# A change to a kernel

A Trainium2 kernel in raw Bass. Each change is traced through the code before it is run; then its result is given, and at the end why.

## The inputs

From the reference program:

~~~python
kernel_name = 'mk_flamingo_gated_d2_seqx_r4_1506d0'
~~~

The reference program's inputs, by name, type and shape:

~~~text
x: float32 [8, 256, 1024]
ctx_4096: float32 [8, 256, 1024]
g_xattn: float32 [2]
g_ffn: float32 [2]
L0_ffn_gate_w: float32 [16, 1024]
L0_ffn_u: float32 [1792, 1024]
L0_ffn_g: float32 [1792, 1024]
L0_ffn_d: float32 [1024, 1792]
L1_xattn_Wq: float32 [1024, 1024]
L1_xattn_bq: float32 [1024]
L1_xattn_Wk: float32 [1024, 1024]
L1_xattn_bk: float32 [1024]
L1_ffn_w_gate: float32 [512, 1024]
L1_ffn_s_wgate: float32 [512]
L1_ffn_w_up: float32 [512, 1024]
L1_ffn_s_wup: float32 [512]
L1_ffn_w_down: float32 [1024, 512]
L1_ffn_s_wdown: float32 [1024]
L1_ffn_inv_gate: float32 [1024]
L1_ffn_inv_up: float32 [1024]
L1_ffn_inv_inter: float32 [512]
~~~

## The kernel

This version passes the check below. Parts that the changes do not touch are left out, as marked.

~~~python
from contextlib import ExitStack, contextmanager
import numpy as np
import concourse.bass as bass
from concourse import mybir
from concourse.alu_op_type import AluOpType as ALU
F32 = mybir.dt.float32
F32R = mybir.dt.float32r
BF16 = mybir.dt.bfloat16
I32 = mybir.dt.int32
U32 = mybir.dt.uint32
ACT = mybir.ActivationFunctionType
AX_X = mybir.AxisListType.X
P = 128
B, L, D = 8, 256, 1024
TILES = B * L // P
KD = D // P
EPS = 1e-5
# ... lines 18 to 21 left out
def phase_semaphores(nc, reuse=False):
    held = []
    def take(name):
        held.append(nc.alloc_semaphore(name=name))
# ... lines 26 to 30 left out
def split_product(pe, out, a, b, first=True, last=True):
# ... lines 32 to 34 left out
def full_product(pe, out, a, b, first=True, last=True):
    return pe.matmul(out, a, b, start=first, stop=last)
def at_least(eng, sem, n):
    if not isinstance(n, int) or n > 0:
        eng.wait_ge(sem, n)
def column(vector, i):
    return vector[i:i + 1].rearrange("(a b) -> a b", a=1).partition_broadcast(P).rearrange("p a b -> p (a b)")
def fourier_tables():
    w = np.pi / L
    p = np.arange(P)[:, None].astype(np.float64)
    k = np.arange(P)[None, :].astype(np.float64)
    sign = (-1.0) ** np.arange(P)
    def kinds(at):
        return np.stack([np.cos(2 * k * w * at), np.sin(2 * k * w * at), np.cos((2 * k + 1) * w * at), np.sin((2 * k + 1) * w * at)], 1)
    middle = p - (L - 1) / 2
    rows = kinds(middle)
    rows[:, 1, 0] = np.sin(np.pi * middle[:, 0])
    last = np.zeros((3, P, P))
    last[0, 0, 0] = L
    last[1, 0] = -2 * rows[:, 2].sum(0)
    last[2, 0] = sign
    lags = kinds(p)
    lags[:, 1, 0] = 0
    lags[0, 1, 0] = 1
    lags[0, 3] = -sign
    found = np.concatenate([P + np.arange(P), (P - np.arange(P)) % P])[None, :]
    angle = 2 * np.pi * p * found / L
# ... lines 62 to 75 stand in the diff
def lag_attention(nc, x, ctx, gate, tables, Wk, Wk_home, X, scales_after, produced):
    C = 512
    with ExitStack() as ctx_:
        def sb(name, shape, dt=F32):
            return ctx_.enter_context(nc.sbuf_tensor("la_" + name, shape, dt))
        held = ctx_.enter_context(phase_semaphores(nc, reuse=True))
        def sem(name):
            return held("la_" + name)
        bank = [ctx_.enter_context(nc.psum_tensor(f"la_bank{i}", [P, 512], F32)) for i in range(8)]
# ... lines 85 to 91 stand in the diff
        wt = sb("wt", [P, 4, L])
        rest = sb("rest", [P, L])
        top = sb("top", [P, 4, 16])
        neg_max = sb("neg_max", [P, 4])
        spare = sb("spare", [P, 1])
        nextv = sb("nextv", [P, 8])
        wsum = sb("wsum", [P, 4])
        wrec = sb("wrec", [P, 4])
        wT = sb("wT", [P, 2, C])
        oprod = sb("oprod", [P, 4, C])
        osum = sb("osum", [P, 4, C])
        v_less = sb("v_less", [P, 2, C])
# ... lines 104 to 111 stand in the diff
        def table(kind_off, n):
            return tab[:, kind_off:kind_off + n]
        def rows_t(kind):
            return table(ROWS_AT + kind * P, P)
        def last_t(kind):
            return tab[0:1, LAST_AT + kind * P:LAST_AT + (kind + 1) * P]
        def lags_t(kind):
# ... lines 119 to 131 stand in the diff
        scales_after.signal_with(sem)
        x_in = sem("x_in")
        v_in = [sem(f"v_in{h}") for h in range(2)]
        block = ctx_.enter_context(nc.Block())
        U = 2 * B
        halfsl = lambda h: slice(h * C, (h + 1) * C)
        def steps(eng, step):
            def one(u, b, h):
# ... lines 140 to 144 left out
            for u in range(-2, 2):
                one(u, u // 2, u % 2)
            with eng.Fori(1, B - 2) as b:
                one(2 * b, b, 0)
                one(2 * b + 1, b, 1)
# ... lines 150 to 152 left out
        def _(sp):
            def load_x(b):
                at_least(sp, x_in, 16 * b)
                sp.dma_start(X[:, bass.ds(2 * b, 2), :], x[bass.ds(b, 1)].rearrange("o (j p) d -> p (o j) d", p=P)).then_inc(x_in, 16)
# ... lines 157 to 162 left out
            sp.dma_start(tab[:, 0:LAGS_AT], tables[:, 0:LAGS_AT]).then_inc(s["tab_in"], 16)
            sp.dma_start(graw[:], column(gate, 0)).then_inc(s["gate_in"], 16)
            load_v(1, 0, 1)
            sp.dma_start(tab[:, LAGS_AT:], tables[:, LAGS_AT:]).then_inc(s["tab_rest"], 16)
            load_x(1)
            load_x(2)
            def fill(tile):
                sp.dma_start(produced[bass.ds(tile * P, P), :], zeros[:]).then_inc(s["filled"], 16)
# ... lines 171 to 186 left out
        def _(pool):
            pool.memset(ident[:], 1.0).then_inc(s["pchain"], 1)
            pool.wait_ge(s["pchain"], 1)
            pool.affine_select(out=ident[:], in_=ident[:], compare_op=ALU.is_equal, fill=0.0, base=0,
                               pattern=[[-1, P]], channel_multiplier=1).then_inc(s["consts"], 1)
            pool.memset(no_first[:], 1.0).then_inc(s["pchain"], 1)
            pool.wait_ge(s["pchain"], 2)
            pool.memset(no_first[0:1, :], 0.0).then_inc(s["consts"], 1)
# ... lines 195 to 198 left out
            def v_halves(u, b, h):
                pool.wait_ge(v_in[h], 16 * (b + 1))
                pool.tensor_tensor(v_less[:, h, :], v_raw[:, h, 0, :], v_raw[:, h, 1, :], ALU.subtract).then_inc(s["v_fold"], 1)
                pool.tensor_tensor(v_raw[:, h, 0, :], v_raw[:, h, 0, :], v_raw[:, h, 1, :], ALU.add).then_inc(s["v_fold"], 1)
            def q_halves(u):
                pool.wait_ge(s["q_ready"], 2 * u + 2)
                pool.tensor_tensor(q_less[:], q_n[:, 0, :], q_n[:, 1, :], ALU.subtract).then_inc(s["q_fold"], 1)
                pool.tensor_tensor(q_n[:, 0, :], q_n[:, 0, :], q_n[:, 1, :], ALU.add).then_inc(s["q_fold"], 1)
            def w_halves(u, g):
                pool.wait_ge(s["wdone"], 4 * u + 2 * g + 2)
                two = slice(2 * g, 2 * g + 2)
                a, b = wt[:, two, 1:P], wt[:, two, P + 1:L]
                pool.tensor_tensor(w_less[:, two, 1:P], a, b, ALU.subtract).then_inc(s["w_fold"], 1)
                pool.tensor_copy(w_less[:, two, 0:1], wt[:, two, P:P + 1]).then_inc(s["w_fold"], 1)
                pool.tensor_tensor(a, a, b, ALU.add).then_inc(s["w_fold"], 1)
            def c_sums(u):
                at_least(pool, s["prods"], 4 * u + 2)
                at_least(pool, s["corr_pe"], 2 * u)
                pool.tensor_tensor(cs[:, 0, :], prod[:, 0, :], prod[:, 1, :], ALU.add).then_inc(s["sums"], 1)
                at_least(pool, s["prods"], 4 * u + 4)
                pool.tensor_tensor(cs[:, 1, :], prod[:, 2, :], prod[:, 3, :], ALU.subtract).then_inc(s["sums"], 1)
            def o_sum(u, i):
                at_least(pool, s["out_pe"], u)
                at_least(pool, s["oprods"], 8 * u + 2 * i + 2)
                a = 2 * (i % 2)
                pool.tensor_tensor(osum[:, i, :], oprod[:, a, :], oprod[:, a + 1, :],
                                   ALU.add if i % 2 == 0 else ALU.subtract).then_inc(s["osums"], 1)
            def step(on, due):
                before, now, after, next2 = on(-1), on(0), on(1), on(2)
                if next2:
                    v_halves(*next2)
                if before:
                    for i in range(4):
                        o_sum(before[0], i)
                if after:
# ... lines 234 to 242 stand in the diff
                    norm.on_pool(pool, due)
            steps(pool, step)
        @block.scalar
        def _(act):
            act.wait_ge(s["gate_in"], 16)
            act.activation(tg[:], graw[:], ACT.Tanh).then_inc(s["tgd"], 1)
            act.wait_ge(s["consts"], 2)
            def normalise(u, b, h, j):
                at_least(act, s["spec_q"], u)
                tile = 2 * b + j
                xs = X[:, bass.ds(tile, 1), halfsl(h)]
# ... lines 254 to 272 stand in the diff
                act.activation(corr[:, 2 * g:2 * g + 2, :].rearrange("p a l -> p (a l)"), bank[2 + g][:],
                               ACT.Copy).then_inc(s["corr_sb"], 1)
            def exponent(u, c):
                at_least(act, s["maxed"], 4 * u + c + 1)
                at_least(act, s["wtr"], u)
                act.activation(wt[:, c, :], corr[:, c, :], ACT.Exp, bias=neg_max[:, c:c + 1]).then_inc(s["exed"], 1)
            def share(u, c):
                act.wait_ge(s["wrec"], 4 * u + c + 1)
                act.activation(wt[:, c, :], wt[:, c, :], ACT.Identity, scale=wrec[:, c:c + 1]).then_inc(s["wdone"], 1)
            def weights_out(u):
                for j in range(2):
                    at_least(act, s["wtr"], u + 1)
                    at_least(act, s["wspec"], u)
                    act.activation(wT[:, j, :], bank[6 + j][:], ACT.Copy).then_inc(s["wt_ready"], 1)
            def step(on, due):
                now, after, next2 = on(0), on(1), on(2)
# ... lines 289 to 313 stand in the diff
            steps(act, step)
        @block.vector
        def _(dve):
            n = [0]
            def link(ins):
                n[0] += 1
                ins.then_inc(s["dchain"], 1)
# ... lines 321 to 333 stand in the diff
                        return dve.memset(spare[:], 0.0)
                    w = wt[:, c, :]
                    if part == 0:
                        at_least(dve, s["exed"], 4 * u + c + 1)
                        count("top_chain", dve.scalar_tensor_tensor(out=w, in0=rest[:], scalar=LOWEST, in1=w, op0=ALU.is_equal,
                                                                    op1=ALU.mult, accum_out=wsum[:, c:c + 1]))
                    else:
                        dve.reciprocal(wrec[:, c:c + 1], wsum[:, c:c + 1]).then_inc(s["wrec"], 1)
                for c in range(4):
# ... lines 343 to 346 left out
                    count("top_chain", dve.max(top[:, c, 0:8], corr[:, c, :]))
                    reached("top_chain")
                    dve.tensor_scalar(neg_max[:, c:c + 1], top[:, c, 0:1], -1.0, None, ALU.mult).then_inc(s["maxed"], 1)
                    count("top_chain", dve.match_replace(rest[:], top[:, c, 0:8], corr[:, c, :], LOWEST))
                    reached("top_chain")
# ... lines 352 to 354 left out
                    count("top_chain", dve.tensor_copy(nextv[:, 0:TOPK - 8], top[:, c, 8:TOPK]))
                    reached("top_chain")
                    dve.memset(spare[:], 0.0)
# ... lines 358 to 360 left out
                reached("top_chain")
                finish(3, 1)
            counted = {}
            PER_UNIT = {"top_chain": 20, "wdone2": 4}
# ... lines 365 to 368 left out
                at_least(dve, s[name], counted[name] + counted["base " + name])
            def o_products(u, h):
                at_least(dve, s["wspec"], u + 1)
                at_least(dve, s["v_ev2"], u + 1)
                pairs = (((0, 4), (2, 5)), ((2, 4), (1, 5)), ((3, 6), (4, 7)), ((4, 6), (3, 7)))
# ... lines 374 to 393 stand in the diff
                top_lags(u, between)
                assert all(counted[name] == each for name, each in PER_UNIT.items()), counted
            def step(on, due):
                before, now, after = on(-1), on(0), on(1)
                def output_spectra():
                    if before:
                        o_products(before[0], before[2])
                    if after:
                        c_products(after[0], after[2])
                if now:
                    lags(now[0], output_spectra)
                else:
                    output_spectra()
                if before:
                    add(*before)
# ... lines 409 to 422 stand in the diff
            pe.wait_ge(s["tab_in"], 16)
            pe.wait_ge(s["consts"], 1)
            def spectra(u, b, h):
                more, less, last = v_raw[:, h, 0, :], v_less[:, h, :], v_raw[0:1, h, 1, :]
                at_least(pe, s["v_fold"], 2 * u + 2)
                at_least(pe, s["corr_sb"], 2 * u)
                full_product(pe, bank[2][:], rows_t(0), more, True, False)
                full_product(pe, bank[2][:], last_t(0), last, False, True)
                full_product(pe, bank[3][:], rows_t(1), less).then_inc(s["spec_v1"], 1)
                at_least(pe, s["q_fold"], 2 * u + 2)
                at_least(pe, s["prods"], 4 * u)
                full_product(pe, bank[0][:], rows_t(0), q_n[:, 0, :])
                full_product(pe, bank[1][:], rows_t(1), q_less[:]).then_inc(s["spec_q"], 1)
                at_least(pe, s["v_ev1"], u + 1)
                full_product(pe, bank[2][:], rows_t(2), more, True, False)
                full_product(pe, bank[2][:], last_t(1), last, False, True)
                full_product(pe, bank[3][:], rows_t(3), less).then_inc(s["spec_v2"], 1)
            def correlate(u):
                at_least(pe, s["sums"], 2 * u + 2)
                at_least(pe, s["v_ev2"], u + 1)
                for c in range(4):
                    cols = slice(c * P, (c + 1) * P)
                    o = bank[2 + c // 2][:, (c % 2) * L:(c % 2 + 1) * L]
                    for i in range(2):
                        m = full_product(pe, o, cs[:, i, cols], lag_t(i), i == 0, i == 1)
                    if c % 2:
                        m.then_inc(s["corr_pe"], 1)
            def turn_weights(u):
                at_least(pe, s["w_fold"], 6 * u + 6)
                at_least(pe, s["oprods"], 8 * u)
# ... lines 453 to 456 left out
            def weight_spectra(u):
                more, less, first = wT[:, 0, :], wT[:, 1, :], wT[0:1, 1, :]
                at_least(pe, s["wt_ready"], 2 * u + 2)
                at_least(pe, s["added"], u)
                full_product(pe, bank[4][:], lags_t(0), more, True, False)
                full_product(pe, bank[4][:], last_t(2), first, False, True)
                full_product(pe, bank[5][:], lags_t(1), less, True, False)
                full_product(pe, bank[5][:], sign_t, more, False, True)
# ... lines 465 to 473 stand in the diff
                if after:
                    spectra(*after)
                if before:
                    positions(before[0])
                if after:
                    if isinstance(after[0], int) and after[0] == 0:
                        pe.wait_ge(s["tab_rest"], 16)
                    correlate(after[0])
                if now:
                    turn_weights(now[0])
                    weight_spectra(now[0])
            steps(pe, step)
EXPERTS, INTER = 16, 112
UP_COLS = 2 * INTER
# ... lines 488 to 540 stand in the diff
    return buffer[:, n // 2, (n % 2) * 512:(n % 2 + 1) * 512]
def merged_product(pe, out, W, n):
    for k in range(KD):
        last = pe.matmul(out, W[1][:, k, (n // 2) * P:(n // 2 + 1) * P], W[0][:, k, (n % 2) * 512:(n % 2 + 1) * 512],
                         start=(k == 0), stop=(k == KD - 1))
    return last
def route(nc, gate_wT, X, norm, normal, token_of, token, place, slots, weights, first_tile, Wq, W, M32, bq, bk,
          shift, key_bias, constant):
    with ExitStack() as ctx:
        def sb(name, shape, dt=F32):
            return ctx.enter_context(nc.sbuf_tensor("rt_" + name, shape, dt))
        held = ctx.enter_context(phase_semaphores(nc))
        def sem(name):
            return held("rt_" + name)
        RING = 4
        bank = [ctx.enter_context(nc.psum_tensor(f"rt_bank{i}", [P, 512], F32)) for i in range(8)]
# ... lines 557 to 560 left out
        before = sb("before", [P, P])
# ... lines 562 to 584 left out
        s = {n: sem(n) for n in names}
        stored = [sem(f"stored{i}") for i in range(RING)]
        block = ctx.enter_context(nc.Block())
        @block.sync
        def _(sp):
            sp.dma_start(gw[:], gate_wT.rearrange("(k p) e -> p k e", p=P)).then_inc(s["gw_in"], 16)
            sp.dma_start(b_raw[:, 0, :], bq).then_inc(s["b_in"], 16)
            sp.dma_start(b_raw[:, 1, :], bk).then_inc(s["b_in"], 16)
# ... lines 593 to 602 left out
        def _(pool):
            pool.memset(ones[:], 1.0).then_inc(s["one"], 1)
            pool.wait_ge(s["one"], 1)
# ... lines 606 to 611 left out
            pool.iota(token[:], pattern=[[P, TILES]], base=0, channel_multiplier=1).then_inc(s["one"], 1)
# ... lines 613 to 615 left out
        def _(act):
            def normalise(t):
# ... lines 618 to 620 left out
                act.activation(xn[:, t % RING, :], X[:, t, :], ACT.Identity, scale=norm.scale[:, t:t + 1],
                               bias=norm.shift[:, t:t + 1]).then_inc(s["xn_ready"], 1)
            normalise(0)
            normalise(1)
            for t in range(TILES):
# ... lines 626 to 630 left out
                act.activation(xnT[t % 2][:, 0:4, :].rearrange("p a b -> p (a b)"), bank[2 * (t % 2)][:], ACT.Copy).then_inc(s["xnT_act"], 1)
            act.wait_ge(s["gap_ready"], 1)
            act.activation(gap[:], gap[:], ACT.Exp).then_inc(s["ex_ready"], 1)
            for n in range(EARLY):
                act.wait_ge(s["m_pe"], n + 1)
                act.activation(merged_part(M32, n), bank[n % 4][:], ACT.Copy).then_inc(s["m_out"], 1)
            act.wait_ge(s["key_sum"], 1)
            for c in (0, 2):
                act.activation(key_bias[:, :, c], key_sum[:], ACT.Copy).then_inc(s["key_hi"], 1)
        @block.vector
        def _(dve):
            dve.memset(key_bias[:, :, 3].bitcast(F32), 0.0)
            dve.wait_ge(s["b_in"], 32)
            dve.tensor_tensor(bb[:], b_raw[:, 0, :], b_raw[:, 1, :], ALU.mult).then_inc(s["dot"], 1)
            dve.wait_ge(s["dot"], 1)
            dve.tensor_reduce(b_sum[:], bb[:], AX_X, ALU.add).then_inc(s["dot"], 1)
            def weigh(v, k):
                w, factor, total = W[v][:, k, :], b_raw[:, v, k:k + 1], by_bias[:, v, :]
                if k == 0:
                    made = dve.tensor_scalar(total, w, factor, None, ALU.mult)
                else:
                    dve.wait_ge(s["by_bias"], KD * v + k)
                    made = dve.scalar_tensor_tensor(out=total, in0=w, scalar=factor, in1=total, op0=ALU.mult, op1=ALU.add)
                made.then_inc(s["by_bias"], 1)
# ... lines 655 to 662 left out
            def link(ins):
                nonlocal n
                n += 1
                ins.then_inc(s["chain"], 1)
                dve.wait_ge(s["chain"], n)
            dve.wait_ge(s["logits"], TILES)
            link(dve.tensor_copy(logit[:].rearrange("p t e -> p (t e)"), bank[4][:, 0:TILES * EXPERTS]))
            for t in range(TILES):
                last = dve.max(top[:, t, :], logit[:, t, :])
            link(last)
            for t in range(TILES):
                last = dve.max_index(top_at[:, t, :], top[:, t, :], logit[:, t, :])
# ... lines 675 to 679 left out
            for k in range(2):
                last = dve.tensor_tensor(is_k[k][:], experts, chosen[:, :, k].unsqueeze(2).broadcast_to([P, TILES, EXPERTS]),
                                         ALU.is_equal)
            link(last)
            dve.tensor_tensor(both[:], is_k[0][:], is_k[1][:], ALU.add).then_inc(s["chain"], 1)
# ... lines 685 to 713 left out
            dve.tensor_tensor(place[:], place[:], place_tile[:], ALU.add).then_inc(s["placed"], 1)
# ... lines 715 to 724 left out
        def _(pe):
# ... lines 726 to 767 left out
def experts(nc, gate_up, down, normal, token_of, token, place, produced, first_tile, W, M32):
    with ExitStack() as ctx:
        held = ctx.enter_context(phase_semaphores(nc))
        def sb(name, shape, dt=F32):
            return ctx.enter_context(nc.sbuf_tensor("ex_" + name, shape, dt))
        def sem(name):
            return held("ex_" + name)
        bank = [ctx.enter_context(nc.psum_tensor(f"ex_bank{i}", [P, 512], F32)) for i in range(8)]
# ... lines 776 to 782 left out
        spare = sb("spare", [P, 1], I32)
# ... lines 784 to 798 left out
        def _(sp):
# ... lines 800 to 818 left out
        def _(pool):
# ... lines 820 to 846 left out
        def _(act):
# ... lines 848 to 870 left out
        def _(dve):
# ... lines 872 to 887 left out
        def _(pe):
# ... lines 889 to 923 left out
def context_attention(nc, produced, slots, weights, ffn_gate, features, features_T, M32, M, shift, key_bias, constant, gate, X,
                      after):
    with ExitStack() as ctx:
        def sb(name, shape, dt=F32):
            return ctx.enter_context(nc.sbuf_tensor("xa_" + name, shape, dt))
# ... lines 929 to 931 left out
        def sem(name):
            return held("xa_" + name)
        bank = [ctx.enter_context(nc.psum_tensor(f"xa_bank{i}", [P, 512], F32)) for i in range(8)]
        norm = BatchScale(nc, ctx, "ln")
        norm.signal_with(sem)
        after.signal_with(sem)
        got = [sb(f"got{i}", [P, D]) for i in range(2)]
        gates = sb("gates", [P, 3])
        tg_ffn, tg, half_constant = gates[:, 0:1], gates[:, 1:2], gates[0:2, 2:3]
        row_gate = weights[:].rearrange("p t k -> p (t k)")
        small_u = sb("small_u", [P, 4], U32)
        at = [small_u[:, i:i + 1] for i in range(2)]
        spare, nought = (small_u[:, i:i + 1] for i in (2, 3))
# ... lines 945 to 955 left out
        small = sb("small", [P, 4, 2])
# ... lines 957 to 959 left out
        s = {n: sem(n) for n in names}
        arrived = [sem(f"arrived{i}") for i in range(2)]
# ... lines 962 to 973 left out
        def _(sp):
            sp.dma_start(tg, column(gate, 1)).then_inc(s["gate_in"], 16)
            sp.dma_start(tg_ffn, column(ffn_gate, 0)).then_inc(s["gate_in"], 16)
            def step(b, before, now, more, two):
                if now:
                    at_least(sp, s["s_pe"], KD * b)
                    sp.dma_start(fT[:], features_T[bass.ds(b, 1)].rearrange("o (k p) t -> p (o k) t", p=P)).then_inc(s["fT_in"], 16)
                    at_least(sp, s["out_pe"], 4 * b)
                    sp.dma_start(f[:], features[bass.ds(b, 1)].rearrange("o (j p) d -> p (o j) d", p=P)).then_inc(s["f_in"], 16)
            batches(sp, step)
        @block.gpsimd
        def _(pool):
            pool.memset(nought, 0).then_inc(s["nought"], 1)
            pool.wait_ge(s["nought"], 1)
            def gather(b, i):
                n = 4 * b + i
                at_least(pool, s["combined"], n - 1)
                pool.tensor_tensor(at[i % 2], slots[:].rearrange("p t k -> p (t k)")[:, bass.ds(n, 1)], nought, ALU.add).then_inc(s["at"], 1)
                pool.wait_ge(s["at"], 2 * n + 1)
                pool.tensor_tensor(spare, nought, nought, ALU.add).then_inc(s["at"], 1)
                pool.indirect_dma_start(out=got[i % 2][:], out_offset=None, in_=produced,
                                        in_offset=bass.IndirectOffsetOnAxis(ap=at[i % 2], axis=0)).then_inc(arrived[i % 2], 16)
            gather(0, 0)
            gather(0, 1)
            pool.memset(ident[:], 1.0).then_inc(s["one"], 1)
            pool.wait_ge(s["one"], 1)
# ... lines 1000 to 1036 left out
        def _(act):
            for m in range(KD):
                part = (slice(None), slice(None), slice(m * P, (m + 1) * P))
                act.activation(M[0][part], M32[part], ACT.Copy).then_inc(s["m_hi"], 1)
            act.wait_ge(s["gate_in"], 32)
            act.activation(tg_ffn, tg_ffn, ACT.Tanh).then_inc(s["tg_done"], 1)
            act.activation(tg, tg, ACT.Tanh).then_inc(s["tg_done"], 1)
            act.wait_ge(s["consts"], 1)
            act.wait_ge(s["row_gate"], 2)
            act.activation(ones[:], ident[0:2, 0:2], ACT.Identity, scale=0.0, bias=1.0).then_inc(s["ones"], 1)
            def normalise(b):
                for j in range(2):
                    tile = 2 * b + j
                    act.wait_ge(norm.ready, b + 1)
                    at_least(act, s["gains"], 3 * (b - 1))
                    at_least(act, s["p_turned"], b - 1)
                    act.activation(xn[:, j, :], X[:, bass.ds(tile, 1), :], ACT.Identity, scale=norm.scale[:, bass.ds(tile, 1)],
                                   bias=norm.shift[:, bass.ds(tile, 1)]).then_inc(s["xn_ready"], 1)
            def rows_high(b):
                for i in range(4):
                    act.wait_ge(s["turned"], 2 * b + i // 2 + 1)
                    at_least(act, s["a_pe"], KD * b)
                    act.activation(xT[0][:, 4 * (i % 2):4 * (i % 2) + 4, (i // 2) * P:(i // 2 + 1) * P],
                                   bank[turned_bank[i]][:].rearrange("p (k t) -> p k t", k=4), ACT.Copy).then_inc(s["xT_hi"], 1)
            def a_out(b, m):
                act.wait_ge(s["a_pe"], KD * b + m + 1)
                at_least(act, s["s_pe"], KD * b + m - AHEAD + 1)
                act.activation(A[:, m % AHEAD, :], bank[2 + m % 2][:, 0:L], ACT.Identity, bias=shift[:, m:m + 1]).then_inc(s["a_out"], 1)
            def step(b, before, now, more, two):
# ... lines 1066 to 1075 left out
                if before:
                    act.wait_ge(s["p_turned"], b)
                    at_least(act, s["out_pe"], 4 * (b - 1))
                    act.activation(pT[:].rearrange("p a b -> p (a b)"), bank[4][:], ACT.Copy).then_inc(s["pT_out"], 1)
# ... lines 1080 to 1090 left out
        def _(dve):
            dve.wait_ge(s["tg_done"], 2)
            dve.tensor_scalar(row_gate, row_gate, tg_ffn, None, ALU.mult).then_inc(s["row_gate"], 1)
            dve.tensor_scalar(half_constant, constant[0:2, :], 0.5, None, ALU.mult).then_inc(s["row_gate"], 1)
            dve.wait_ge(s["row_gate"], 2)
            def combine(b, i):
# ... lines 1097 to 1099 left out
                x = X[:, bass.ds(2 * b + i // 2, 1), :].rearrange("p o d -> p (o d)")
                dve.scalar_tensor_tensor(out=x, in0=got[i % 2][:], scalar=row_gate[:, bass.ds(n, 1)], in1=x,
                                         op0=ALU.mult, op1=ALU.add).then_inc(s["combined"], 1)
            def rows_low(b):
                for i in range(4):
                    dve.wait_ge(s["xT_hi"], 4 * b + i + 1)
                    part = (slice(None), slice(4 * (i % 2), 4 * (i % 2) + 4), slice((i // 2) * P, (i // 2 + 1) * P))
                    dve.tensor_tensor(xT[1][part], bank[turned_bank[i]][:].rearrange("p (k t) -> p k t", k=4),
                                      xT[0][part].bitcast(F32), ALU.subtract).then_inc(s["xT_lo"], 1)
            for i in range(4):
# ... lines 1110 to 1116 stand in the diff
                combine(1, i)
            def step(b, before, now, more, two):
                if before:
                    dve.wait_ge(s["s_pe"], KD * b)
                    for j in range(2):
                        last = dve.tensor_reduce(row_max[:, j:j + 1], bank[4 + j][:, 0:L], AX_X, ALU.max)
                    last.then_inc(s["chain"], 1)
                    dve.wait_ge(s["chain"], b)
                    dve.tensor_scalar(bias, row_max, -SCORE_SCALE, None, ALU.mult).then_inc(s["maxed"], 2)
                if now:
                    dve.wait_ge(s["row_hi"], b + 1)
                    dve.scalar_tensor_tensor(out=row[1][:], in0=row_bank, scalar=half_constant,
                                             in1=row[0][:].bitcast(F32), op0=ALU.add, op1=ALU.subtract).then_inc(s["row_lo"], 1)
                if before:
                    dve.wait_ge(s["exped"], 2 * b)
                    dve.tensor_reduce(row_sum, prob, AX_X, ALU.add).then_inc(s["gains"], 1)
                    dve.wait_ge(s["gains"], 3 * (b - 1) + 1)
                    dve.reciprocal(row_sum, row_sum).then_inc(s["gains"], 1)
                    dve.wait_ge(s["gains"], 3 * (b - 1) + 2)
                    dve.tensor_scalar(row_gain, row_sum, tg, None, ALU.mult).then_inc(s["gains"], 1)
                    dve.wait_ge(s["gains"], 3 * (b - 1) + 3)
# ... lines 1138 to 1144 stand in the diff
                    for i in range(4):
                        j, h = i // 2, i % 2
                        dve.wait_ge(s["out_pe"], 4 * (b - 1) + i + 1)
                        x = X[:, bass.ds(2 * (b - 1) + j, 1), h * 512:(h + 1) * 512].rearrange("p o d -> p (o d)")
                        dve.scalar_tensor_tensor(out=x, in0=bank[turned_bank[i]][:], scalar=row_gain[:, j:j + 1], in1=x,
                                                 op0=ALU.mult, op1=ALU.add).then_inc(s["added"], 1)
                if two:
                    combine(b + 2, 1)
                if before:
                    dve.wait_ge(s["added"], 4 * b)
# ... lines 1155 to 1162 stand in the diff
                    rows_low(b + 1)
            batches(dve, step)
        @block.tensor
        def _(pe):
            pe.wait_ge(s["consts"], 1)
            pe.wait_ge(s["ones"], 1)
            def turn(b):
                at_least(pe, s["added"], 4 * (b - 1))
# ... lines 1171 to 1206 left out
            def outputs(b):
                pe.wait_ge(s["pT_out"], b + 1)
                pe.wait_ge(s["f_in"], 16 * (b + 1))
                for i in range(4):
# ... lines 1211 to 1213 left out
                    mm.then_inc(s["out_pe"], 1)
# ... lines 1215 to 1244 left out
def quantised_ffn(nc, w_gate_T, w_up_T, w_down_T, s_gate, s_up, s_down, inv_gate, inv_up, inv_inter, gate, X, norm, out):
    KH = HIDDEN // P
    with ExitStack() as ctx:
        def sb(name, shape, dt=F32):
            return ctx.enter_context(nc.sbuf_tensor("qf_" + name, shape, dt))
        held = ctx.enter_context(phase_semaphores(nc))
        def sem(name):
            return held("qf_" + name)
        bank = [ctx.enter_context(nc.psum_tensor(f"qf_bank{i}", [P, 512], F32)) for i in range(8)]
# ... lines 1254 to 1259 left out
        tg = sb("tg", [P, 1])
# ... lines 1261 to 1264 left out
        xs = [sb("xs_g", [P, D]), sb("xs_u", [P, D])]
# ... lines 1266 to 1280 left out
        s = {n: sem(n) for n in names}
        w_in = [sem(f"w_in{i}") for i in range(2)]
        vec_in = [sem(f"vec_in{i}") for i in range(6)]
# ... lines 1284 to 1286 left out
        def pipeline(eng, step):
            def one(t):
# ... lines 1289 to 1298 left out
        def _(sp):
            sp.dma_start(tg[:], column(gate, 1)).then_inc(s["gate_in"], 16)
# ... lines 1301 to 1315 left out
            with sp.Fori(0, TILES) as t:
                sp.wait_ge(s["added"], t + 1)
                sp.dma_start(ov[bass.ds(t, 1)].rearrange("o p d -> p (o d)"), final[:]).then_inc(s["stored"], 16)
            sp.wait_ge(s["stored"], 16 * TILES)
        @block.gpsimd
        def _(pool):
            pool.memset(minus_magic[:], -MAGIC).then_inc(s["consts"], 1)
            pool.memset(plus_magic[:], MAGIC).then_inc(s["consts"], 1)
            pool.memset(ident[:], 1.0).then_inc(s["one"], 1)
            pool.wait_ge(s["one"], 1)
# ... lines 1326 to 1329 left out
            def step(on):
                a, m, e = on(2), on(0), on(-2)
                if a is not None:
                    for i, ready in enumerate(("xg_ready", "xu_ready")):
                        pool.wait_ge(s["xf_ready"], a + 1)
                        at_least(pool, s["magic_x"], 2 * (a - 1) + i + 1 if not (isinstance(a, int) and a == 0) else 0)
                        pool.tensor_tensor(xs[i][:], xf[:], smooth[i][:], ALU.mult).then_inc(s[ready], 1)
                if e is not None:
                    pool.wait_ge(s["y_ready"], 2 * e + 2)
                    at_least(pool, s["stored"], 16 * e)
                    pool.tensor_tensor(final[:], y[:], tile_of(X, e), ALU.add).then_inc(s["added"], 1)
                if m is not None:
# ... lines 1342 to 1345 left out
                    pool.tensor_tensor(hs[:], hidden_b[:], smooth_h[:], ALU.mult).then_inc(s["hs"], 1)
            pipeline(pool, step)
        @block.scalar
        def _(act):
            act.wait_ge(s["gate_in"], 16)
            act.activation(tg[:], tg[:], ACT.Tanh).then_inc(s["tg_done"], 1)
# ... lines 1352 to 1355 left out
            def step(on):
# ... lines 1357 to 1384 left out
                if a is not None:
                    at_least(act, s["xg_ready"], a)
                    at_least(act, s["xu_ready"], a)
                    act.activation(xf[:], tile_of(X, a), ACT.Identity,
                                   scale=norm.scale[:, bass.ds(a, 1)], bias=norm.shift[:, bass.ds(a, 1)]).then_inc(s["xf_ready"], 1)
            pipeline(act, step)
        @block.vector
        def _(dve):
# ... lines 1393 to 1425 left out
                        dve.tensor_reduce(peak[:, i:i + 1], xs[i][:], AX_X, ALU.max, apply_absolute_value=True).then_inc(s["chain"], 1)
                    dve.wait_ge(s["chain"], 3 * a + 2)
                    dve.tensor_scalar(scale_x[:, bass.ds(a, 1), :].rearrange("p o c -> p (o c)"), peak[:], 1.0 / QMAX, 1e-8, ALU.mult, ALU.max)
                    dve.tensor_scalar(scale_now[:], peak[:], 1.0 / QMAX, 1e-8, ALU.mult, ALU.max).then_inc(s["chain"], 1)
# ... lines 1430 to 1441 left out
        def _(pe):
# ... lines 1443 to 1477 left out
OUTPUT = (B, L, D)
def build(nc, x, ctx, ctx_T, g_xattn, g_ffn, router_T, gate_up, down, Wq, bq, Wk, bk, w_gate_T, w_up_T, w_down_T,
# ... lines 1480 to 1483 left out
    with ExitStack() as stack:
        def sb(name, shape, dt=F32):
            return stack.enter_context(nc.sbuf_tensor(name, shape, dt))
        shift = sb("shift", [P, KD])
        key_bias = sb("key_bias", [P, KD, 4], F32R)
        constant = sb("constant", [P, 1])
        X = sb("X", [P, TILES, D])
        running = BatchScale(nc, stack, "running_ln")
        with ExitStack() as projection:
            def with_guest(name, guest):
                at = -(-nc.sbuf_base // 32) * 32
# ... lines 1495 to 1502 left out
            with ExitStack() as lists:
                token = lists.enter_context(nc.sbuf_tensor("token", [P, TILES], I32))
                place = lists.enter_context(nc.sbuf_tensor("place", [P, TILES * 2], U32))
                W = [Wk_home, lists.enter_context(nc.sbuf_tensor("Wq", [P, KD, D], F32))]
# ... lines 1507 to 1511 left out
def kernel(**inputs):
# ... lines 1513 to 1532 left out
    for name, array in laid_out.items():
        arrays["in_" + name] = np.ascontiguousarray(array)
        args.append(nc.dram_tensor("in_" + name, arrays["in_" + name].shape, mybir.dt.from_np(array.dtype), kind="ExternalInput").ap())
    args.append(nc.dram_tensor("result", OUTPUT, F32, kind="ExternalOutput").ap())
# ... lines 1537 to 1539 left out
~~~

## The check

Each version is built for the chip and then run in the instruction-level simulator with its race detector on. The run must end, and the outputs must be finite and agree with the reference within bounds. A version can fail by a data race, a semaphore race, a deadlock, NaN or inf, wrong values, a read of memory that it has not written, or a refusal by the build. The simulator fills memory that was never written with NaN and refuses most reads of bytes that still belong to an earlier tile.

## Change 1, to the kernel above

~~~diff
--- before.py
+++ after.py
@@ -62,14 +62,17 @@
     lag = np.stack([2 * np.cos(angle), 2 * np.sin(angle)], 0) / L
     lag[0, 0] = 1 / L
     lag[1, 0] = (-1.0) ** found[0] / L
-    pos = kinds(p + 0.5).transpose(1, 2, 0) * 2
-    pos[0, 0] = 1
-    pos[1, 0] = -np.sin(np.pi * (p[:, 0] + 0.5))
-    pos /= 2 * L
+    pos = []
+    for at in (p + 0.5, L - 0.5 - p):
+        one = kinds(at).transpose(1, 2, 0) * 2
+        one[0, 0] = 1
+        one[1, 0] = -np.sin(np.pi * at[:, 0])
+        pos.append(one / (2 * L))
+    pos = np.stack(pos, 1)
     parts = [rows.reshape(P, -1), *last, lags.reshape(P, -1), lag.transpose(1, 0, 2).reshape(P, -1),
-             pos.transpose(1, 0, 2).reshape(P, -1), sign[:, None] * (k == 0)]
+             pos.transpose(2, 0, 1, 3).reshape(P, -1), sign[:, None] * (k == 0)]
     return np.concatenate(parts, 1).astype(np.float32)
-ROWS_AT, LAST_AT, LAGS_AT, LAG_AT, POS_AT, SIGN_AT = 0, 4 * P, 7 * P, 11 * P, 11 * P + 2 * L, 15 * P + 2 * L
+ROWS_AT, LAST_AT, LAGS_AT, LAG_AT, POS_AT, SIGN_AT = 0, 4 * P, 7 * P, 11 * P, 11 * P + 2 * L, 19 * P + 2 * L
 TABLE_COLS = SIGN_AT + P
 def mirrored(x):
     return np.concatenate([x[:, :P], x[:, P:][:, ::-1]], 1)
@@ -85,7 +88,7 @@
         tab = sb("tab", [P, TABLE_COLS])
         v_raw = sb("v_raw", [P, 2, 2, C])
         q_n = sb("q_n", [P, 2, C])
-        vs = sb("v_spec", [P, 2, 5, C])
+        vs = sb("v_spec", [P, 3, 5, C])
         prod = sb("prod", [P, 4, C])
         cs = sb("cross", [P, 2, C])
         corr = sb("corr", [P, 4, L])
@@ -104,8 +107,8 @@
         q_less = sb("q_less", [P, C])
         w_less = sb("w_less", [P, 4, P])
         tg = sb("tg", [P, 1])
-        less_tg = sb("less_tg", [P, 1])
         graw = sb("graw", [P, 1])
+        act_spare = sb("act_spare", [P, 1])
         no_first = sb("no_first", [P, 1])
         zeros = sb("zeros", [P, D])
         ident = sb("ident", [P, P])
@@ -119,13 +122,13 @@
             return table(LAGS_AT + kind * P, P)
         def lag_t(kind):
             return table(LAG_AT + kind * L, L)
-        def pos_t(kind):
-            return table(POS_AT + kind * P, P)
+        def pos_t(kind, j):
+            return table(POS_AT + (2 * kind + j) * P, P)
         sign_t = table(SIGN_AT, P)
         names = """tab_in tab_rest gate_in Wk_in zeroed filled consts added dchain
                    q_ready spec_q spec_v1 spec_v2 v_ev1 v_ev2 prods sums
                    corr_pe corr_sb maxed exed wdone wdone2 wtr wt_ready wspec
-                   oprods osums out_pe top_chain pchain achain tgd v_fold q_fold w_fold wrec plus half_added""".split()
+                   oprods osums out_pe top_chain pchain achain tgd v_fold q_fold w_fold wrec""".split()
         s = {n: sem(n) for n in names}
         norm = BatchScale(nc, ctx_, "first_ln")
         norm.signal_with(sem)
@@ -234,9 +237,10 @@
                     c_sums(after[0])
                 if now:
                     w_halves(now[0], 0)
-                    w_halves(now[0], 1)
                 if next2:
                     q_halves(next2[0])
+                if now:
+                    w_halves(now[0], 1)
                 if before and before[2] == 1:
                     scales_after.on_pool(pool, before[1])
                 if due is not None:
@@ -254,19 +258,24 @@
                 act.wait_ge(norm.ready, b + 1)
                 scale, bias = norm.scale[:, bass.ds(tile, 1)], norm.shift[:, bass.ds(tile, 1)]
                 act.activation(q_n[:, j, :], xs, ACT.Identity, scale=scale, bias=bias).then_inc(s["q_ready"], 1)
-            def spectra(u, h, odd):
+            def spectra(u, odd):
+                def to(kind, rows=P):
+                    return vs[0:rows, bass.ds(u % 3, 1), kind, :].rearrange("p o c -> p (o c)")
                 if not odd:
                     at_least(act, s["spec_v1"], u + 1)
-                    at_least(act, s["oprods"], 8 * (u - 1))
-                    act.activation(vs[:, h, 0, :], bank[2][:], ACT.Copy)
-                    act.activation(vs[:, h, 1, :], bank[2][:], ACT.Copy).then_inc(s["achain"], 1)
-                    act.activation(vs[:, h, 2, :], bank[3][:], ACT.Copy, scale=no_first[:, 0:1])
+                    at_least(act, s["oprods"], 8 * (u - 2))
+                    act.activation(act_spare[:], no_first[:], ACT.Copy)
+                    act.activation(to(0), bank[2][:], ACT.Copy)
+                    act.activation(to(1), bank[2][:], ACT.Copy).then_inc(s["achain"], 1)
+                    act.activation(to(2), bank[3][:], ACT.Copy, scale=no_first[:, 0:1])
                     at_least(act, s["achain"], u + 1)
-                    act.activation(vs[0:1, h, 1, :], bank[3][0:1, :], ACT.Copy).then_inc(s["v_ev1"], 1)
+                    act.activation(act_spare[:], no_first[:], ACT.Copy)
+                    act.activation(to(1, 1), bank[3][0:1, :], ACT.Copy).then_inc(s["v_ev1"], 1)
                 else:
                     at_least(act, s["spec_v2"], u + 1)
-                    act.activation(vs[:, h, 3, :], bank[2][:], ACT.Copy)
-                    act.activation(vs[:, h, 4, :], bank[3][:], ACT.Copy).then_inc(s["v_ev2"], 1)
+                    act.activation(act_spare[:], no_first[:], ACT.Copy)
+                    act.activation(to(3), bank[2][:], ACT.Copy)
+                    act.activation(to(4), bank[3][:], ACT.Copy).then_inc(s["v_ev2"], 1)
             def lags_out(u, g):
                 at_least(act, s["corr_pe"], 2 * u + g + 1)
                 at_least(act, s["wdone2"], 4 * (u - 1) + 2 * g + 2)
@@ -289,25 +298,22 @@
                 if now:
                     exponent(now[0], 0)
                     exponent(now[0], 1)
-                if after:
-                    spectra(after[0], after[2], False)
-                if now:
                     share(now[0], 0)
                 if after:
-                    spectra(after[0], after[2], True)
+                    spectra(after[0], False)
                 if next2:
                     for j in range(2):
                         normalise(*next2, j)
+                if after:
+                    spectra(after[0], True)
                 if now:
                     exponent(now[0], 2)
                     share(now[0], 1)
                     exponent(now[0], 3)
                     share(now[0], 2)
+                    share(now[0], 3)
                 if after:
                     lags_out(after[0], 0)
-                if now:
-                    share(now[0], 3)
-                if after:
                     lags_out(after[0], 1)
                 if now:
                     weights_out(now[0])
@@ -321,13 +327,14 @@
                 dve.wait_ge(s["dchain"], n[0])
             link(dve.memset(nextv[:], LOWEST))
             dve.wait_ge(s["tgd"], 1)
-            link(dve.tensor_scalar(less_tg[:], tg[:], -1.0, None, ALU.mult))
+            def v_spectrum(u, kind):
+                return vs[:, bass.ds(u % 3, 1), kind, :].rearrange("p o c -> p (o c)")
             def c_products(u, h):
                 at_least(dve, s["spec_q"], u + 1)
                 at_least(dve, s["v_ev1"], u + 1)
                 at_least(dve, s["sums"], 2 * u)
                 for i, (qk, vk) in enumerate(((0, 0), (1, 2), (1, 1), (0, 2))):
-                    dve.tensor_tensor(prod[:, i, :], bank[qk][:], vs[:, h, vk, :], ALU.mult).then_inc(s["prods"], 1)
+                    dve.tensor_tensor(prod[:, i, :], bank[qk][:], v_spectrum(u, vk), ALU.mult).then_inc(s["prods"], 1)
             def top_lags(u, between):
                 def finish(c, part):
                     if c < 0:
@@ -374,20 +381,14 @@
                 for i, two in enumerate(pairs):
                     at_least(dve, s["osums"], 4 * u + (i - 1 if i >= 2 else 0))
                     for k, (vk, bk) in enumerate(two):
-                        dve.tensor_tensor(oprod[:, 2 * (i % 2) + k, :], bank[bk][:], vs[:, h, vk, :],
+                        dve.tensor_tensor(oprod[:, 2 * (i % 2) + k, :], bank[bk][:], v_spectrum(u, vk),
                                           ALU.mult).then_inc(s["oprods"], 1)
             def add(u, b, h):
                 at_least(dve, s["out_pe"], u + 1)
-                for i, signs in enumerate(((tg, tg), (tg, less_tg))):
-                    if i:
-                        at_least(dve, s["half_added"], 2 * u + 2)
-                    for j in range(2):
-                        xs = X[:, bass.ds(2 * b + j, 1), halfsl(h)]
-                        made = dve.scalar_tensor_tensor(out=xs, in0=bank[4 + i][:].rearrange("p (a c) -> p a c", a=1), scalar=signs[j][:, 0:1],
-                                                        in1=xs, op0=ALU.mult, op1=ALU.add)
-                        if i == 0:
-                            made.then_inc(s["half_added"], 1)
-                made.then_inc(s["added"], 1)
+                for j in range(2):
+                    xs = X[:, bass.ds(2 * b + j, 1), halfsl(h)]
+                    i = dve.scalar_tensor_tensor(out=xs, in0=bank[4 + j][:].rearrange("p (a c) -> p a c", a=1), scalar=tg[:, 0:1], in1=xs, op0=ALU.mult, op1=ALU.add)
+                i.then_inc(s["added"], 1)
             def lags(u, between):
                 for name, each in PER_UNIT.items():
                     counted[name], counted["base " + name] = 0, u * each
@@ -409,14 +410,11 @@
                     if before[2] == 1:
                         at_least(dve, s["added"], before[0] + 1)
                         scales_after.variance(dve, X, before[1])
-                        scales_after.tables(dve, before[1])
                 if due is not None:
                     dve.wait_ge(x_in, 16 * (due + 1))
                     norm.variance(dve, X, due)
-                    norm.tables(dve, due)
             dve.wait_ge(x_in, 16)
             norm.variance(dve, X, 0)
-            norm.tables(dve, 0)
             steps(dve, step)
         @block.tensor
         def _(pe):
@@ -465,9 +463,10 @@
                 full_product(pe, bank[6][:], lags_t(2), more)
                 full_product(pe, bank[7][:], lags_t(3), less).then_inc(s["wspec"], 1)
             def positions(u):
-                for i, (j, first) in enumerate(((0, True), (1, True), (1, False), (0, False))):
-                    at_least(pe, s["osums"], 4 * u + max(i, 1) + 1)
-                    m = full_product(pe, bank[4 + j][:], pos_t(i), osum[:, i, :], first, not first)
+                at_least(pe, s["osums"], 4 * u + 4)
+                for j in range(2):
+                    for i in range(4):
+                        m = full_product(pe, bank[4 + j][:], pos_t(i, j), osum[:, i, :], i == 0, i == 3)
                 m.then_inc(s["out_pe"], 1)
             def step(on, due):
                 before, now, after = on(-1), on(0), on(1)
@@ -488,53 +487,57 @@
 MAX_TILES = 2 * B * L // P + EXPERTS
 ROW_TILES = MAX_TILES + 2
 class BatchScale:
-    LINKS = 6
+    LINKS = 2
+    STEPS = 8
     def __init__(self, nc, ctx, tag):
         def sb(name, shape):
             return ctx.enter_context(nc.sbuf_tensor(f"{tag}_{name}", shape, F32))
         self.tag = tag
         self.stats = sb("stats", [P, 2, 2, 6])
         self.mv = sb("mv", [P, 2, 2])
-        small = sb("small", [P, 5, 2])
-        self.var, self.root, self.power, self.step, self.now = (small[:, i, :] for i in range(5))
+        small = sb("small", [P, 12, 2])
+        self.var, self.root, self.power, self.eps, self.step, self.spare, self.less, self.half, self.more, self.now, self.other, self.one = (small[:, i, :] for i in range(12))
         self.scale, self.shift = (sb(n, [P, TILES]) for n in ("scale", "shift"))
     def signal_with(self, sem):
-        self.chain, self.var_ready, self.power_set, self.root_ready, self.ready = (
-            sem(f"{self.tag}_{n}") for n in ("chain", "var_ready", "power_set", "root_ready", "ready"))
+        self.chain, self.var_ready, self.set, self.links, self.taken, self.ready = (
+            sem(f"{self.tag}_{n}") for n in ("chain", "var_ready", "set", "links", "taken", "ready"))
     def prepare(self, pool):
-        pool.memset(self.power, -0.5).then_inc(self.power_set, 1)
+        for column, value in ((self.power, -0.5), (self.eps, EPS), (self.less, -1.0), (self.half, -0.5), (self.more, 1.5), (self.one, 1.0)):
+            pool.memset(column, value).then_inc(self.set, 1)
+        pool.memset(self.other, 0.0).then_inc(self.taken, 1)
     def on_pool(self, pool, b):
         if isinstance(b, int) and b == 0:
-            pool.wait_ge(self.power_set, 1)
+            pool.wait_ge(self.set, 6)
         pool.wait_ge(self.var_ready, b + 1)
-        pool.tensor_tensor(self.root, self.var, self.power, ALU.pow).then_inc(self.root_ready, 1)
+        mean, variance = self.mv[:, :, 0], self.mv[:, :, 1]
+        def link(i, out, one, two, op):
+            pool.tensor_tensor(out, one, two, op).then_inc(self.links, 1)
+            pool.wait_ge(self.links, self.STEPS * b + i)
+        link(1, self.var, variance, self.eps, ALU.add)
+        link(2, self.root, self.var, self.power, ALU.pow)
+        link(3, self.step, self.root, self.root, ALU.mult)
+        link(4, self.step, self.step, self.var, ALU.mult)
+        link(5, self.step, self.step, self.half, ALU.mult)
+        link(6, self.step, self.step, self.more, ALU.add)
+        link(7, self.now, self.root, self.step, ALU.mult)
+        link(8, self.var, mean, self.less, ALU.mult)
+        pool.tensor_tensor(self.other, self.half, self.half, ALU.mult).then_inc(self.taken, 1)
+        pool.tensor_tensor(self.scale[:, bass.ds(2 * b, 2)], self.now, self.one, ALU.mult)
+        pool.tensor_tensor(self.shift[:, bass.ds(2 * b, 2)], self.var, self.now, ALU.mult).then_inc(self.ready, 1)
+        pool.wait_ge(self.ready, b + 1)
     def variance(self, dve, X, b):
-        dve.memset(self.step, 0.0)
+        dve.memset(self.spare, 0.0)
         for j in range(2):
             for g in range(2):
                 x = X[:, bass.ds(2 * b + j, 1), g * 512:(g + 1) * 512].rearrange("p o d -> p (o d)")
                 last = dve.bn_stats(self.stats[:, j, g, :], x)
         last.then_inc(self.chain, 1)
-        dve.wait_ge(self.chain, self.LINKS * b + 1)
-        dve.memset(self.step, 0.0)
+        dve.wait_ge(self.chain, b + 1)
+        dve.wait_ge(self.taken, b + 1)
+        dve.memset(self.spare, 0.0)
         for j in range(2):
             last = dve.bn_aggr(self.mv[:, j, :], self.stats[:, j, :, :].rearrange("p a b -> p (a b)"))
-        last.then_inc(self.chain, 1)
-        dve.wait_ge(self.chain, self.LINKS * b + 2)
-        dve.tensor_scalar(self.var, self.mv[:, :, 1], EPS, None, ALU.add).then_inc(self.var_ready, 1)
-    def tables(self, dve, b):
-        dve.wait_ge(self.root_ready, b + 1)
-        dve.tensor_tensor(self.step, self.root, self.root, ALU.mult).then_inc(self.chain, 1)
-        dve.wait_ge(self.chain, self.LINKS * b + 3)
-        dve.tensor_tensor(self.step, self.step, self.var, ALU.mult).then_inc(self.chain, 1)
-        dve.wait_ge(self.chain, self.LINKS * b + 4)
-        dve.tensor_scalar(self.step, self.step, -0.5, 1.5, ALU.mult, ALU.add).then_inc(self.chain, 1)
-        dve.wait_ge(self.chain, self.LINKS * b + 5)
-        dve.tensor_tensor(self.now, self.root, self.step, ALU.mult).then_inc(self.chain, 1)
-        dve.wait_ge(self.chain, self.LINKS * b + 6)
-        dve.tensor_scalar(self.scale[:, bass.ds(2 * b, 2)], self.now, 1.0, None, ALU.mult)
-        dve.scalar_tensor_tensor(out=self.shift[:, bass.ds(2 * b, 2)], in0=self.mv[:, :, 0], scalar=-1.0, in1=self.now,
-                                 op0=ALU.mult, op1=ALU.mult).then_inc(self.ready, 1)
+        last.then_inc(self.var_ready, 1)
 EARLY = 4
 SUMS_AT = 1
 def merged_part(buffer, n):
@@ -1110,7 +1113,6 @@
                 combine(0, i)
             dve.wait_ge(s["combined"], 4)
             norm.variance(dve, X, 0)
-            norm.tables(dve, 0)
             combine(1, 0)
             rows_low(0)
             for i in range(1, 4):
@@ -1138,7 +1140,6 @@
                 if more:
                     dve.wait_ge(s["combined"], 4 * (b + 2))
                     norm.variance(dve, X, b + 1)
-                    norm.tables(dve, b + 1)
                 if two:
                     combine(b + 2, 0)
                 if before:
@@ -1155,8 +1156,6 @@
                     after.variance(dve, X, b - 1)
                 if two:
                     combine(b + 2, 2)
-                if before:
-                    after.tables(dve, b - 1)
                 if two:
                     combine(b + 2, 3)
                 if more:
~~~

### Trace

**Step 1. Hunks in order.**
- Tables: `pos` becomes [4,2,k,p]; `SIGN_AT` moves to `19 * P + 2 * L`.
- `vs` goes from 2 to 3 slots; `less_tg` goes, `act_spare` comes; `pos_t(kind, j)`; semaphores `plus` and `half_added` go.
- Pool step: `q_halves` moves between the two `w_halves`.
- ACT: `spectra(u, odd)` writes slot `u % 3`, waits `oprods` at `8 * (u - 2)`; spare activations added; step order changed.
- DVE: `v_spectrum`; `add` uses `bank[4 + j]` once per tile; `tables` calls go.
- PE `positions`: eight matmuls into banks 4 and 5.
- `BatchScale`: arithmetic moves to Pool; semaphores `set`, `links`, `taken`; `small` has 12 columns.
- Context attention: three `tables` calls go.

**Step 2. Are the position tables the same transform?** `kinds(at)` is [p,4,k]; `transpose(1, 2, 0)` gives [4,k,p]. Stacking on axis 1 gives [4,2,k,p], and `transpose(2, 0, 1, 3)` gives [k,4,2,p], so block (kind, j) starts at `(2 * kind + j) * P`, as `pos_t` reads it. Eight blocks give 11P+2L+8P = 19P+2L, so the sign block follows directly.

With `at` replaced by L−at, kinds 0 and 3 keep their value and kinds 1 and 2 change sign. The old code put kinds 0 and 3 in bank 4, 1 and 2 in bank 5, and formed sum and difference with `tg` and `less_tg`. The special row `-np.sin(np.pi * at[:, 0])` also flips for even L. The second tile is position L−1−p plus one half, which is `L - 0.5 - p`. Same values.

**Step 3. Do banks 4 and 5 stay ordered?** `positions(u)` waits `osums` 4u+4. The last `o_sum` waits `oprods` 8u+8, so every DVE read of banks 4 to 7 for u has ended before PE overwrites 4 and 5. Each bank opens with `i == 0` and closes with `i == 3`, one group at a time, so no start flag cuts another group's sum. DVE waits `out_pe` u+1, and `weight_spectra` of the next unit waits `added`. No two engines overlap there.

**Step 4. Can slot `u % 3` be overwritten early?** ACT writes unit a into a%3. The previous owner is a−3. The wait `8 * (u - 2)` means units 0 to a−3 have finished their output products. For a = 0, 1, 2 the number is at most 0 and `at_least` skips it, as those slots are fresh. For a = 3 it is 8, unit 0 done. For a = 15 it is 104, units 0 to 12 done. `c_products(a-3)` stands earlier on DVE. Row 0 of kind 1 is written twice, with the `achain` wait between. Readers wait `v_ev1` and `v_ev2`, carried by the last write of each part. Ordered throughout. Whether `%` on a loop expression is lowered is not visible in the printed lines; the Trainium skill does not say.

**Step 5. Are the spare activations legal?** `act_spare` is an SBUF [P,1] written from `no_first`. ACT waits `consts` 2 at the start, and the second increment is on `pool.memset(no_first[0:1, :], 0.0)`. The source is written and the destination is never read. Between its writes of `act_spare` ACT waits `achain`, `spec_v2` or the next `spec_v1`, each given behind the earlier write.

**Step 6. Does the new ACT order form a cycle?** Step n: exponents 0 and 1, `share(0)`, `spectra(n+1, False)`, normalise(n+2), `spectra(n+1, True)`, then the rest. `share(0)` needs `wrec` 4n+1, from DVE `finish(0,1)`. DVE also runs `between`, whose `c_products(n+1)` needs `v_ev1`, which now comes after `share(0)`. So `between` must not precede `finish(0,1)`. The call lies in omitted lines. The old ACT order already had exponent 1 ahead of the even spectra, so `between` comes after `neg_max` of column 1. `finish(0,0)` reads `rest`, so it must come before column 1's `match_replace` rewrites it, hence early in column 1. The place of `finish(0,1)` against `between` is not printed; nothing printed shows a cycle, and the doubt stays open.

**Step 7. Other waits of the reordering.** Pool `w_halves(n,0)` needs share 1, which is behind normalise(n+2) and `spectra(n+1, True)`. Those need PE `spectra(n+1)`, which needs `q_fold` 2(n+1)+2 from Pool's previous step, `v_fold` from the same earlier step, `corr_sb` 2(n+1) from ACT's previous step, `prods` 4(n+1) from DVE's previous step, and `v_ev1` already given. `q_halves(n+2)` comes after, and its `q_ready` is by then met. `share(3)` before `lags_out` needs only `wrec`; `lags_out` needs `corr_pe`, whose sums Pool makes before `w_halves`. No loop closes.

**Step 8. BatchScale counts.** `prepare` gives `set` 6 and `taken` 1. `variance(0)` waits `chain` 1, `taken` 1, and its last `bn_aggr` gives `var_ready` 1. `on_pool(0)` has links 1 to 8, then `taken` 2, then `ready` 1. For b = 1: `chain` 2, `taken` 2, links 9 to 16. For b = 7: `taken` 8, links 57 to 64, `ready` 8. `STEPS = 8` matches the eight links.

**Step 9. Are the bytes of the scale ordered?** `mv` is read by links 1 and 8, both waited for before the `taken` increment, so DVE's next `bn_aggr` is behind those reads. `var` is reused for minus the mean after link 4 last read it as variance. `scale` has no increment of its own, but every Q7 core runs it before `shift`, and completion of `shift` joins all cores. `pool.wait_ge(self.ready, b + 1)` guards the next rewrite. Operands are SBUF, legal on GpSimd. The Newton step −0.5·r²·v+1.5 is unchanged.

**Step 10. Is `set` waited for when b is an expression?** `scales_after.on_pool` may first see b−1 as an expression and skip that wait. DVE cannot reach `var_ready` without `taken` 1, and that increment is on the memset issued after the six column memsets on the same cores. So `taken`, then `var_ready`, covers them.

**Step 11. Does context attention call `prepare` for both objects?** Those lines are left out. `norm.on_pool` with an integer 0 needed `power_set` before; for `after` the call is not shown. If it were missing, `after.variance` would stop at `taken`. Open, without a printed line against it.

**Step 12. Space in lag attention.** Its printed buffers, small ones padded to 32 bytes, add to 110,976 bytes with `vs` at 30,720 and `tab` at 12,288. Outside: `X` 65,536, small ones about 544, and `Wk_home` 32,768 if it is one [P,KD,D] tensor. The total is about 209,824 against about 208 KiB usable by the skill's SBUF page. About 3 KiB stays free. It fits unless the omitted lines hold something large.

**Step 13. Forecast.** No printed line gives a race, a wrong value or an unwritten read. The riskiest new access is the rewrite of `mv` by DVE while Pool computes, closed by `dve.wait_ge(self.taken, b + 1)`. The remaining doubts are space, the place of `between`, `prepare` for `after`, and `u % 3` on a loop expression. The version is expected to pass.

Verdict before the run: it passes the check (chance of passing: 77 in 100).

### Result

The version passed the check.

## Why change 1 passed

A near version failed with a data race:

~~~text
RaceCondition: Single-core race (core 0)
WRITE(running_ln_mv) without proper synchronization with prior op READ(running_ln_mv) which is Pool instruction #882, but this WRITE is only synchronized with Pool instructions through #881.
Prior Instruction I-6022 :  PL TensorTensor wait:S[xa_running_ln_var_ready]>=6 out=[dt.float32@running_ln_small_set:[[24, 128], [1, 2]]] in=[dt.float32@running_ln_mv_set+1:[[4, 128], [2, 2]], dt.float32@running_ln_small_set+6:[[24, 128], [1, 2]]] op=AluOpType.add  update:S[xa_running_ln_links]++1
Current Instruction I-6864 : DVE BNStatsAggregate out=[dt.float32@running_ln_mv_set:[[4, 128], [1, 2]]] in=[dt.float32@running_ln_stats_set:[[24, 128], [1, 12]]] 
~~~

From that version to this one:

~~~diff
--- before.py
+++ after.py
@@ -500,9 +500,10 @@
         self.scale, self.shift = (sb(n, [P, TILES]) for n in ("scale", "shift"))
     def signal_with(self, sem):
-        self.chain, self.var_ready, self.set, self.links, self.ready = (
-            sem(f"{self.tag}_{n}") for n in ("chain", "var_ready", "set", "links", "ready"))
+        self.chain, self.var_ready, self.set, self.links, self.taken, self.ready = (
+            sem(f"{self.tag}_{n}") for n in ("chain", "var_ready", "set", "links", "taken", "ready"))
     def prepare(self, pool):
         for column, value in ((self.power, -0.5), (self.eps, EPS), (self.less, -1.0), (self.half, -0.5), (self.more, 1.5), (self.one, 1.0)):
             pool.memset(column, value).then_inc(self.set, 1)
+        pool.memset(self.other, 0.0).then_inc(self.taken, 1)
     def on_pool(self, pool, b):
         if isinstance(b, int) and b == 0:
@@ -521,7 +522,8 @@
         link(7, self.now, self.root, self.step, ALU.mult)
         link(8, self.var, mean, self.less, ALU.mult)
-        pool.tensor_tensor(self.other, self.half, self.half, ALU.mult)
+        pool.tensor_tensor(self.other, self.half, self.half, ALU.mult).then_inc(self.taken, 1)
         pool.tensor_tensor(self.scale[:, bass.ds(2 * b, 2)], self.now, self.one, ALU.mult)
         pool.tensor_tensor(self.shift[:, bass.ds(2 * b, 2)], self.var, self.now, ALU.mult).then_inc(self.ready, 1)
+        pool.wait_ge(self.ready, b + 1)
     def variance(self, dve, X, b):
         dve.memset(self.spare, 0.0)
@@ -532,4 +534,5 @@
         last.then_inc(self.chain, 1)
         dve.wait_ge(self.chain, b + 1)
+        dve.wait_ge(self.taken, b + 1)
         dve.memset(self.spare, 0.0)
         for j in range(2):
~~~

The change moves the scale arithmetic from DVE to Pool, so `mv`, formerly written and read by DVE alone, now crosses engines: `dve.bn_aggr(self.mv[:, j, :], ...)` writes it, and Pool reads it in link 1 (variance) and link 8 (mean). Before the change the `tables` calls ran on DVE, which waited for `root_ready` and read the mean itself, before the next batch's `bn_aggr`.

The near version lacked `taken`. Its message names the pair: Pool I-6022, the link 1 add waiting for `xa_running_ln_var_ready` >= 6 (batch 5), and a later DVE `BNStatsAggregate`, I-6864, writing `running_ln_mv`; the batch is likely 6. `var_ready` orders Pool behind DVE, but nothing ordered DVE's next write behind Pool's reads.

In the passing version, the `taken` increment is issued only after Pool has waited for all eight links, and `dve.wait_ge(self.taken, b + 1)` stands before `bn_aggr`. The first `taken`, from `prepare`, lets batch 0 through. Batch 7 waits for 8, reached after `on_pool(6)`. The added `pool.wait_ge(self.ready, b + 1)` likewise stops the next batch's links from rewriting `now` and `var` while `scale` and `shift` read them; the message shows only the `mv` pair.

The deciding rule, that a rewrite needs a wait covering the other engine's reads, comes from the message; the Trainium skill's overview calls unsynced concurrent access to the same memory a real hazard.

On a chip. No chip run of this version is shown, and a pass in the simulator leaves that open.

The trace in hindsight. Step 9 decided it: it names links 1 and 8 as the readers of `mv` and the `taken` wait as what holds back the next `bn_aggr`; step 8 recounts those values correctly. Its space total, 209,824 bytes, and the 104 for unit 15 both recompute.

Steps 6, 10, 11 and 12 lean on left-out lines: the place of `between`, the form of b, `prepare` for `after`, and the size of `Wk_home`. The pass settles the doubts left open: no deadlock was met, `after` had its first `taken`, the buffers fit, and `u % 3` on a loop expression built.

To carry over. When arithmetic on a reused small buffer moves to another engine, check not only the wait that makes the reader follow the writer, but also a wait that holds the next write until every read of the buffer has completed.
